# Rebalancing the engines of a 16-head graph-attention and layer-norm kernel: input low-part split moved to GpSimd, final normalisation moved to ScalarE, VectorE softmax chain interleaved, split window started earlier

A Trainium2 kernel in raw Bass, reviewed for correctness before it was run.

## The reference

~~~python
import numpy as np
import jax
import jax.numpy as jnp
def _softmax(x, axis=-1):
    return jax.nn.softmax(x, axis=axis)
def _gelu(x):
    return jax.nn.gelu(x, approximate=True)
def _silu(x):
    return jax.nn.silu(x)
def _sigmoid(x):
    return jax.nn.sigmoid(x)
def _layernorm(x, axis=-1, eps=1e-05):
    m = jnp.mean(x, axis=axis, keepdims=True)
    v = jnp.var(x, axis=axis, keepdims=True)
    return (x - m) / jnp.sqrt(v + eps)
def _scatter_add(tgt, idx, src, axis=0):
    return tgt.at[idx].add(src)
def _segment_sum(src, seg, n):
    return jax.ops.segment_sum(src, seg, n)
kernel_name = 'mk_adj_resnorm_d1_adj_r2_5a28fe'
def setup_inputs(seed: int=0):
    np.random.seed(seed)
    _w = jnp.asarray
    def _rec_inputs():
        import jax
        import jax.numpy as jnp
        _gk = jax.random.key(seed)
        x = 7.22e-05 + 1 * jax.random.normal(jax.random.fold_in(_gk, 1), (128, 128, 512), jnp.float32)
        _a = jax.random.bernoulli(jax.random.fold_in(_gk, 2), 0.125, (128, 128, 128))
        _a = jnp.logical_or(_a, jnp.swapaxes(_a, -1, -2))
        _a = jnp.logical_or(_a, jnp.eye(128, dtype=bool))
        _af = _a.astype(jnp.float32)
        _af = _af * jax.random.uniform(jax.random.fold_in(_gk, 3), (128, 128, 128), jnp.float32, 0.05, 4.42607)
        adj = _af
        return (x, adj)
    x, adj = _rec_inputs()
    def _L0_gnn_setup():
        import jax, jax.numpy as jnp
        import numpy as np
        NUM_HEADS = 16
        key = jax.random.key(seed)
        ks = jax.random.split(key, 7)
        B, N, D = (16, 256, 512)
        return {'x': jax.random.normal(ks[0], (B, N, D), dtype=jnp.float32), 'spatial_encoding': jax.random.normal(ks[1], (B, N, N), dtype=jnp.float32), 'edge_encoding': jax.random.normal(ks[2], (B, N, N), dtype=jnp.float32), 'Wq': jax.random.normal(ks[3], (D, D), dtype=jnp.float32) * D ** (-0.5), 'Wk': jax.random.normal(ks[4], (D, D), dtype=jnp.float32) * D ** (-0.5), 'Wv': jax.random.normal(ks[5], (D, D), dtype=jnp.float32) * D ** (-0.5), 'Wo': jax.random.normal(ks[6], (D, D), dtype=jnp.float32) * D ** (-0.5)}
    _L0_gnn_all = _L0_gnn_setup()
    _L0_gnn_in = {k: v for k, v in _L0_gnn_all.items() if k in ('Wq', 'Wk', 'Wv', 'Wo')}
    del _L0_gnn_all
    return {'x': x, 'adj': adj, 'L0_gnn_Wq': _L0_gnn_in['Wq'], 'L0_gnn_Wk': _L0_gnn_in['Wk'], 'L0_gnn_Wv': _L0_gnn_in['Wv'], 'L0_gnn_Wo': _L0_gnn_in['Wo']}
def reference(x, adj, L0_gnn_Wq, L0_gnn_Wk, L0_gnn_Wv, L0_gnn_Wo):
    import jax
    import jax.numpy as jnp
    def _L0_gnn_ref(x, spatial_encoding, edge_encoding, Wq, Wk, Wv, Wo):
        import jax, jax.numpy as jnp
        import numpy as np
        NUM_HEADS = 16
        B, N, D = x.shape
        H = NUM_HEADS
        hd = D // H
        scale = D ** (-0.5)
        def split_heads(t):
            return t.reshape(B, N, H, hd).transpose(0, 2, 1, 3)
        q = split_heads(x @ Wq.T)
        k = split_heads(x @ Wk.T)
        v = split_heads(x @ Wv.T)
        bias = (spatial_encoding + edge_encoding)[:, None]
        a = jnp.einsum('bhnd,bhmd->bhnm', q, k) * scale + bias
        row_nonzero = jnp.any(a != 0, axis=-1, keepdims=True)
        a = jnp.where(row_nonzero, a, -jnp.inf)
        p = jax.nn.softmax(a, axis=-1)
        p = jnp.where(jnp.isnan(p), 0.0, p)
        o = jnp.einsum('bhnm,bhmd->bhnd', p, v)
        o = o.transpose(0, 2, 1, 3).reshape(B, N, D)
        return o @ Wo.T
    x = _layernorm(x + _L0_gnn_ref(x, adj, adj, L0_gnn_Wq, L0_gnn_Wk, L0_gnn_Wv, L0_gnn_Wo), axis=-1)
    return x
_drawn_inputs = setup_inputs
def setup_inputs(seed=0):
    import zlib
    import numpy as np
    out = dict(_drawn_inputs(seed))
    spreads = {}
    factors = {}
    for name, (base, spread) in spreads.items():
        noise = np.random.default_rng([zlib.crc32(name.encode()), seed]).standard_normal(out[name].shape)
        drawn = base * np.exp(spread * noise) if base else spread * noise
        out[name] = jnp.asarray(drawn.astype(out[name].dtype))
    for name, factor in factors.items():
        out[name] = (out[name] * factor).astype(out[name].dtype)
    return out
~~~

## The kernel before

This version passed the check below.

~~~python
from contextlib import ExitStack
import concourse.bass as bass
from concourse import mybir
F32 = mybir.dt.float32
F32R = mybir.dt.float32r
ALU = mybir.AluOpType
ACT = mybir.ActivationFunctionType
AX = mybir.AxisListType
P = 128
GRAPHS = 128
NODES = 128
D = 512
HEADS = 16
HD = D // HEADS
CH = D // P
TILES = CH
TH = HEADS // TILES
GG = 4
GROUPS = GRAPHS // GG
SPG = TILES * GG
PAIR = 2
STEPS = PAIR * SPG
ITERS = GROUPS // PAIR
SCALE = float(D) ** -0.5
EPS = 1e-5
BIG = 3.0e38
INF = float("inf")
PLAN = [("q", 1, 0), ("v", 0, 1), ("v", 1, 1), ("k", 2, 0),
        ("q", 2, 0), ("o", 0, -1), ("o", 1, -1), ("k", 3, 0),
        ("q", 3, 0), ("o", 2, -1), ("o", 3, -1), ("k", 0, 1),
        ("q", 0, 1), ("v", 2, 1), ("v", 3, 1), ("k", 1, 1)]
FIRST = [("k", 0), ("q", 0), ("v", 0), ("v", 1), ("v", 2), ("v", 3), ("k", 1)]
ORDER = "kqvo"
WEIGHT = {"q": 0, "k": 1, "v": 2, "o": 3}
SPLIT_AT = 11
LN_LAG = 6
DRAIN = 10 + LN_LAG + 1
class Step:
    def __init__(self, m, r):
        self.m, self.r = m, r
        self.r16 = r % SPG
        self.par = (r // SPG) % PAIR
        self.t = self.r16 // GG
        self.i = r % GG
    def times(self, per, const):
        return self.m * per + const
    def _count(self, per, const, most):
        n = self.m * per + const
        if isinstance(self.m, int) and not 0 < n <= most:
            return None
        return n
    def quad(self, lag):
        return self._count(STEPS, self.r - lag + 1, GROUPS * SPG)
    def phase(self, lag):
        return self._count(PAIR * TILES, self.r // GG - lag + 1, GROUPS * TILES)
    def group(self, ahead):
        return self._count(PAIR, self.r // SPG + ahead + 1, GROUPS)
    def product(self, lag):
        r = self.r - lag
        kind, index, ahead = PLAN[r % SPG]
        g = r // SPG + ahead
        n = self._count(PAIR * GG, GG * g + index + 1, GRAPHS)
        return None if n is None else (kind, index, g % PAIR, n)
def o_slot(tile, par):
    return tile if tile or not par else TILES
def build(nc, xt_d, x_d, adj_d, wq_d, wk_d, wv_d, wo_d, out_d):
    ctx = ExitStack()
    with ctx:
        def sb(name, shape, dt=F32):
            return ctx.enter_context(nc.sbuf_tensor(name, shape, dt))
        def bank(name):
            return ctx.enter_context(nc.psum_tensor(name, [P, 512], F32))
        def sem(name):
            return ctx.enter_context(nc.semaphore(name))
        w_hi = sb("w_hi", [P, 4, CH, D], F32R)
        w_lo = sb("w_lo", [P, 4, CH, D], F32R)
        xt_raw = sb("xt_raw", [P, 2, 512])
        xt_hi = sb("xt_hi", [P, PAIR, CH, 512], F32R)
        xt_lo = sb("xt_lo", [P, PAIR, CH, 512], F32R)
        q_hi = sb("q_hi", [P, 2, 512], F32R)
        q_lo = sb("q_lo", [P, 2, 512], F32R)
        k_hi = sb("k_hi", [P, 512], F32R)
        k_lo = sb("k_lo", [P, 512], F32R)
        kd_hi = sb("kd_hi", [P, 2, GG, TH * NODES], F32R)
        kd_lo = sb("kd_lo", [P, 2, GG, TH * NODES], F32R)
        v_sb = sb("v_sb", [P, PAIR, GG, D])
        x_sb = sb("x_sb", [P, GG, D])
        adj_sb = sb("adj_sb", [P, PAIR, GG, NODES])
        neg_a = sb("neg_a", [P, 2, TH, NODES])
        e_sb = sb("e_sb", [P, 2, TH, NODES])
        e_t = sb("e_t", [P, 2, TH, NODES])
        o_hi = sb("o_hi", [P, TILES + 1, 512], F32R)
        o_lo = sb("o_lo", [P, TILES + 1, 512], F32R)
        ident = sb("ident", [P, P])
        constants = sb("constants", [P, 4])
        ones, eps, minus_half, one_and_half = (constants[:, c:c + 1] for c in range(4))
        neg_max = sb("neg_max", [P, 2, TH])
        neg_min = sb("neg_min", [P, 2, TH])
        sums = sb("sums", [P, 2, TH])
        recip = sb("recip", [P, 2, TH])
        abs_max = sb("abs_max", [P, 2, TH])
        nonzero = sb("nonzero", [P, 2, TH])
        r_inv = sb("r_inv", [P, 2, TH])
        ln_stats = sb("ln_stats", [P, 6])
        mean_var = sb("mean_var", [P, GG, 2])
        ln_tmp = sb("ln_tmp", [P, 6])
        rstd = sb("rstd", [P, GG])
        ps_w = [bank("ps_w0"), bank("ps_w1")]
        ps_s = [bank("ps_s0"), bank("ps_s1")]
        ps_t = [bank("ps_t0"), bank("ps_t1")]
        ps_o = [bank("ps_o0"), bank("ps_o1")]
        consts = sem("consts")
        CONSTS = 6
        zeroed = sem("zeroed")
        w_loaded = {(kind, c): sem(f"w{kind}_loaded{c}") for kind in ORDER for c in range(CH)}
        w_hi_done = sem("w_hi_done")
        w_lo_done = sem("w_lo_done")
        xt_staged = {(g, c): sem(f"xt_staged{g}{c}") for g in range(PAIR) for c in range(CH)}
        xt_loaded = [sem(f"xt_loaded{n}") for n in range(2)]
        x_loaded = sem("x_loaded")
        adj_loaded = [sem(f"adj_loaded{n}") for n in range(PAIR)]
        adj_done = sem("adj_done")
        xt_hi_done = sem("xt_hi_done")
        xt_lo_done = sem("xt_lo_done")
        made = {kind: sem(f"{kind}_made") for kind in "qkvo"}
        v_copied = sem("v_copied")
        q_hi_done = sem("q_hi_done")
        q_lo_done = sem("q_lo_done")
        k_hi_done = sem("k_hi_done")
        k_lo_done = sem("k_lo_done")
        kd_done = sem("kd_done")
        scores_done = sem("scores_done")
        biased = sem("biased")
        min_done = sem("min_done")
        exp_done = sem("exp_done")
        turned = sem("turned")
        turned_copied = sem("turned_copied")
        values_done = sem("values_done")
        abs_done = sem("abs_done")
        nonzero_done = sem("nonzero_done")
        recip_done = sem("recip_done")
        r_done = sem("r_done")
        normalised = sem("normalised")
        o_hi_done = sem("o_hi_done")
        o_lo_done = sem("o_lo_done")
        added = sem("added")
        stats_done = sem("stats_done")
        mean_done = sem("mean_done")
        pool_step = sem("pool_step")
        rstd_done = sem("rstd_done")
        normed = sem("normed")
        stored = sem("stored")
        def iterations(eng, step):
            for r in range(STEPS):
                step(Step(0, r))
            with eng.Fori(1, ITERS - 1) as m:
                for r in range(STEPS):
                    step(Step(m, r))
            for r in range(STEPS + DRAIN):
                step(Step(ITERS - 1, r))
        w_stage = {"k": v_sb[:, 1], "q": x_sb[:, :, :], "v": v_sb[:, 0], "o": v_sb[:, 1]}
        xt_stage = {(g, c): buffer[:, c % 2].rearrange("p a b -> p (a b)")
                    for g, c, buffer in ((0, 0, neg_a), (0, 1, neg_a), (0, 2, e_sb), (0, 3, e_sb), (1, 0, e_t), (1, 1, e_t))}
        xt_stage[1, 2] = xt_raw[:, 0, :]
        xt_stage[1, 3] = xt_raw[:, 1, :]
        block = ctx.enter_context(nc.Block())
        @block.sync
        def _(sp):
            def stage_w(kind, c):
                sp.dma_start(w_stage[kind][:, c], {"q": wq_d, "k": wk_d, "v": wv_d, "o": wo_d}[kind][:, c]
                             ).then_inc(w_loaded[kind, c], 16)
            def stage_chunk(g, c):
                sp.dma_start(xt_stage[g, c], xt_d[g, c]).then_inc(xt_staged[g, c], 16)
            for c in range(CH):
                stage_chunk(0, c)
                stage_w("k", c)
            for c in range(CH):
                stage_w("q", c)
            for c in range(CH):
                stage_w("v", c)
            sp.dma_start(adj_sb[:, 0], adj_d[0]).then_inc(adj_loaded[0], 16)
            for c in range(CH):
                stage_chunk(1, c)
            for c in range(CH):
                if c == 0:
                    sp.wait_ge(w_hi_done, CH)
                    sp.wait_ge(w_lo_done, CH)
                stage_w("o", c)
            def step(s):
                g = s.r // SPG
                for c in range(CH):
                    if s.r16 == (0 if c < 2 else SPLIT_AT + c - 1) and (n := s.group(2)) is not None:
                        before = s.times(PAIR * CH, CH * (g + 2) + c - 1)
                        sp.wait_ge(xt_hi_done, before)
                        sp.wait_ge(xt_lo_done, before)
                        sp.dma_start(xt_raw[:, c % 2, :], xt_d[n - 1, c]).then_inc(xt_loaded[c % 2], 16)
                if s.r16 == 0 and (n := s.group(1)) is not None:
                    if (n1 := s.quad(1)) is not None:
                        sp.wait_ge(biased, n1)
                    sp.dma_start(adj_sb[:, 1 - s.par], adj_d[n - 1]).then_inc(adj_loaded[1 - s.par], 16)
                if (p := s.product(LN_LAG)) is not None and p[0] == "o":
                    sp.wait_ge(normed, p[3])
                    sp.dma_start(out_d[s.times(PAIR, (s.r - LN_LAG) // SPG - 1), :, p[1], :],
                                 x_sb[:, p[1], :]).then_inc(stored, 16)
                if s.r16 == 1 and (n := s.group(-1)) is not None:
                    if s.group(-2) is not None:
                        sp.wait_ge(stored, s.times(16 * GG * PAIR, 16 * GG * (g - 1)))
                    sp.dma_start(x_sb[:, :, :], x_d[n - 1]).then_inc(x_loaded, 16)
            sp.wait_ge(w_hi_done, 2 * CH)
            sp.wait_ge(w_lo_done, 2 * CH)
            iterations(sp, step)
            sp.wait_ge(stored, 16 * GRAPHS)
        @block.gpsimd
        def _(pool):
            pool.memset(ident[:, :], 0.0).then_inc(consts, 1)
            pool.memset(ones, 1.0).then_inc(consts, 1)
            pool.memset(eps, EPS).then_inc(consts, 1)
            pool.memset(minus_half, -0.5).then_inc(consts, 1)
            pool.memset(one_and_half, 1.5).then_inc(consts, 1)
            pool.memset(kd_hi[:, :, :, :].bitcast(F32), 0.0).then_inc(zeroed, 1)
            pool.wait_ge(consts, 5)
            pool.affine_select(out=ident[:, :], in_=ident[:, :], compare_op=ALU.not_equal, fill=1.0,
                               base=0, pattern=[[-1, P]], channel_multiplier=1).then_inc(consts, 1)
            def spread(slot):
                for dense, diagonal in ((k_hi, kd_hi), (k_lo, kd_lo)):
                    for h in range(TH):
                        rows = slice(HD * h, HD * (h + 1))
                        out = diagonal[rows, slot, :, h * NODES:(h + 1) * NODES]
                        block = dense[rows, :].bitcast(F32).rearrange("p (g n) -> p g n", g=GG)
                        if dense is k_hi and h == 0:
                            pool.tensor_tensor(out, block, constants[rows, 0:1].unsqueeze(2).to_broadcast([HD, GG, NODES]),
                                               ALU.mult)
                        else:
                            last = pool.tensor_scalar(out, block, 1.0, 0.0, ALU.mult, ALU.add)
                last.then_inc(kd_done, 1)
            pool.wait_ge(zeroed, 2)
            pool.wait_ge(consts, CONSTS)
            pool.wait_ge(k_hi_done, 1)
            pool.wait_ge(k_lo_done, 1)
            spread(0)
            def latest(s, kind, lag):
                for more in range(lag, lag + 2 * SPG):
                    if (p := s.product(more)) is not None and p[0] == kind:
                        return p[3]
            def step(s):
                if (p := s.product(1)) is not None and p[0] == "k":
                    pool.wait_ge(k_hi_done, p[3])
                    pool.wait_ge(k_lo_done, p[3])
                    if (n1 := s.quad(1)) is not None:
                        pool.wait_ge(scores_done, n1)
                    if (n1 := latest(s, "o", 4)) is not None:
                        pool.wait_ge(rstd_done, n1)
                    spread(p[1] % 2)
                if (p := s.product(3)) is not None and p[0] == "o":
                    i = p[1]
                    ve, y, vy, vyy, half, rest = (ln_tmp[:, c:c + 1] for c in range(6))
                    before = GG * ((s.r - 3) // SPG - 1) + i
                    def own(c):
                        pool.wait_ge(pool_step, s.times(6 * PAIR * GG, 6 * before + c))
                    pool.wait_ge(kd_done, latest(s, "k", 1))
                    pool.wait_ge(mean_done, p[3])
                    pool.tensor_tensor(ve, mean_var[:, i, 1:2], eps, ALU.add).then_inc(pool_step, 1)
                    own(1)
                    pool.tensor_tensor(y, ve, minus_half, ALU.pow).then_inc(pool_step, 1)
                    own(2)
                    pool.tensor_tensor(vy, ve, y, ALU.mult).then_inc(pool_step, 1)
                    own(3)
                    pool.tensor_tensor(vyy, vy, y, ALU.mult).then_inc(pool_step, 1)
                    own(4)
                    pool.tensor_tensor(half, vyy, minus_half, ALU.mult).then_inc(pool_step, 1)
                    own(5)
                    pool.tensor_tensor(rest, half, one_and_half, ALU.add).then_inc(pool_step, 1)
                    own(6)
                    pool.tensor_tensor(rstd[:, i:i + 1], y, rest, ALU.mult).then_inc(rstd_done, 1)
            iterations(pool, step)
        @block.tensor
        def _(pe):
            def split_product(out, chunks, lhs_hi, lhs_lo, rhs_hi, rhs_lo, before=None):
                for c in range(chunks):
                    if before:
                        before(c)
                    pe.matmul(out, lhs_lo(c), rhs_hi(c), start=(c == 0), stop=False)
                    pe.matmul(out, lhs_hi(c), rhs_lo(c), start=False, stop=False)
                for c in range(chunks):
                    last = pe.matmul(out, lhs_hi(c), rhs_hi(c), start=False, stop=(c == chunks - 1))
                return last
            def weight_product(kind, index, par, out, before=None):
                w, cols = WEIGHT[kind], slice(index * P, (index + 1) * P)
                if kind in "qk":
                    last = split_product(out, CH, lambda c: w_hi[:, w, c, cols], lambda c: w_lo[:, w, c, cols],
                                         lambda c: xt_hi[:, par, c, :], lambda c: xt_lo[:, par, c, :], before)
                elif kind == "v":
                    last = split_product(out, CH, lambda c: xt_hi[:, par, c, cols], lambda c: xt_lo[:, par, c, cols],
                                         lambda c: w_hi[:, w, c, :], lambda c: w_lo[:, w, c, :], before)
                else:
                    last = split_product(out, CH, lambda c: o_hi[:, o_slot(c, par), cols],
                                         lambda c: o_lo[:, o_slot(c, par), cols],
                                         lambda c: w_hi[:, w, c, :], lambda c: w_lo[:, w, c, :], before)
                last.then_inc(made[kind], 1)
            released = {"v": v_copied, "k": k_lo_done, "q": q_lo_done, "o": added}
            for u, (kind, index) in enumerate(FIRST):
                def before(c):
                    n = CH * ORDER.index(kind) + c + 1
                    if kind == "k":
                        pe.wait_ge(xt_hi_done, c + 1)
                        pe.wait_ge(xt_lo_done, c + 1)
                    pe.wait_ge(w_hi_done, n)
                    pe.wait_ge(w_lo_done, n)
                if u >= 2:
                    k2, i2 = FIRST[u - 2]
                    pe.wait_ge(released[k2], i2 + 1)
                weight_product(kind, index, 0, ps_w[(u + 1) % 2][:, :], before if index == 0 else None)
            pe.wait_ge(consts, CONSTS)
            def step(s):
                b = s.r % 2
                if s.quad(0) is not None:
                    if s.i == 0:
                        pe.wait_ge(kd_done, s.phase(0))
                        pe.wait_ge(q_lo_done, s.phase(0))
                    if (n := s.quad(2)) is not None:
                        pe.wait_ge(biased, n)
                    slot, nodes = s.t % 2, slice(s.i * NODES, (s.i + 1) * NODES)
                    split_product(ps_s[b][:, :], 1, lambda c: q_hi[:, slot, nodes], lambda c: q_lo[:, slot, nodes],
                                  lambda c: kd_hi[:, slot, s.i, :], lambda c: kd_lo[:, slot, s.i, :]
                                  ).then_inc(scores_done, 1)
                if (n := s.quad(2)) is not None:
                    if (n4 := s.quad(4)) is not None:
                        pe.wait_ge(turned_copied, n4)
                    pe.wait_ge(normalised, n)
                    for h in range(TH):
                        last = pe.transpose(ps_t[b][:, h * P:(h + 1) * P], e_sb[:, b, h, :], ident[:, :])
                    last.then_inc(turned, 1)
                if (p := s.product(0)) is not None:
                    kind, index, par, n = p
                    for lag in range(2, SPG, 2):
                        if (p2 := s.product(lag)) is not None:
                            pe.wait_ge(released[p2[0]], p2[3])
                            break
                    if kind == "v" and index == 0:
                        pe.wait_ge(xt_hi_done, s.times(PAIR * CH, CH * (s.r // SPG + 2)))
                        pe.wait_ge(xt_lo_done, s.times(PAIR * CH, CH * (s.r // SPG + 2)))
                    if kind == "o" and index == 0:
                        if not isinstance(s.m, int) or s.m == 0:
                            pe.wait_ge(w_hi_done, 4 * CH)
                            pe.wait_ge(w_lo_done, 4 * CH)
                        pe.wait_ge(o_hi_done, s.times(PAIR * TILES, TILES * (s.r // SPG)))
                        pe.wait_ge(o_lo_done, s.times(PAIR * TILES, TILES * (s.r // SPG)))
                    weight_product(kind, index, par, ps_w[b][:, :])
                if (n := s.quad(2)) is not None:
                    r2 = s.r - 2
                    par, t, i = (r2 // SPG) % PAIR, (r2 % SPG) // GG, r2 % GG
                    if r2 % SPG < GG:
                        pe.wait_ge(v_copied, s.times(PAIR * GG, GG * (r2 // SPG) + i + 1))
                    if i == 0 and (n1 := s.phase(2)) is not None:
                        pe.wait_ge(o_lo_done, n1)
                    pe.wait_ge(turned_copied, n)
                    for h in range(TH):
                        cols = slice((TH * t + h) * HD, (TH * t + h + 1) * HD)
                        last = pe.matmul(ps_o[(r2 // GG) % 2][HD * h:HD * (h + 1), i * P:(i + 1) * P], v_sb[:, par, i, cols],
                                         e_t[:, b, h, :], start=True, stop=True)
                    last.then_inc(values_done, 1)
            iterations(pe, step)
        @block.scalar
        def _(act):
            def copy(out, in_, scale=1.0):
                return act.activation(out, in_, ACT.Copy, scale=scale)
            def take(kind, index, par, n, in_, later):
                act.wait_ge(made[kind], n)
                if kind == "v":
                    copy(v_sb[:, par, index, :], in_).then_inc(v_copied, 1)
                elif kind == "q":
                    copy(q_hi[:, index % 2, :], in_, SCALE).then_inc(q_hi_done, 1)
                elif kind == "k":
                    if later:
                        act.wait_ge(kd_done, n - 1)
                    copy(k_hi[:, :], in_).then_inc(k_hi_done, 1)
            def weight_hi(kind, c):
                act.wait_ge(w_loaded[kind, c], 16)
                copy(w_hi[:, WEIGHT[kind], c, :], w_stage[kind][:, c]).then_inc(w_hi_done, 1)
            def staged_hi(g, c):
                act.wait_ge(xt_staged[g, c], 16)
                copy(xt_hi[:, g, c, :], xt_stage[g, c]).then_inc(xt_hi_done, 1)
            def first(u):
                kind, index = FIRST[u]
                take(kind, index, 0, index + 1, ps_w[(u + 1) % 2][:, :], False)
            for c in range(CH):
                staged_hi(0, c)
                weight_hi("k", c)
            for c in range(CH):
                weight_hi("q", c)
            first(0)
            for c in range(CH):
                weight_hi("v", c)
            first(1)
            first(2)
            for c in range(CH):
                staged_hi(1, c)
            first(3)
            for c in range(CH):
                weight_hi("o", c)
            first(4)
            first(5)
            def step(s):
                b = s.r % 2
                if (p := s.product(1)) is not None and p[0] != "o":
                    kind, index, par, n = p
                    if isinstance(s.m, int) and s.m == 0 and (kind, par, index) == ("v", 1, 0):
                        act.wait_ge(w_lo_done, 4 * CH)
                    take(kind, index, par, n, ps_w[1 - b][:, :], True)
                if (n := s.quad(2)) is not None:
                    if (n4 := s.quad(4)) is not None:
                        act.wait_ge(values_done, n4)
                    act.wait_ge(turned, n)
                    copy(e_t[:, b].rearrange("p a b -> p (a b)"), ps_t[b][:, :]).then_inc(turned_copied, 1)
                if (n := s.quad(0)) is not None:
                    if (n2 := s.quad(2)) is not None:
                        act.wait_ge(turned, n2)
                    act.wait_ge(biased, n)
                    for h in range(TH):
                        last = act.activation(e_sb[:, b, h, :], neg_a[:, b, h, :], ACT.Exp, scale=-1.0,
                                              bias=neg_max[:, b, h:h + 1],
                                              accum_out=sums[:, b, h:h + 1])
                    last.then_inc(exp_done, 1)
                c = s.r16 - SPLIT_AT
                if 0 <= c < CH and s.group(2) is not None:
                    g = s.r // SPG
                    if c == 0:
                        act.wait_ge(made["q"], s.times(PAIR * TILES, TILES * (g + 1)))
                    act.wait_ge(xt_loaded[c % 2], s.times(16 * PAIR * 2, 16 * (2 * g + c // 2 + 1)))
                    copy(xt_hi[:, s.par, c, :], xt_raw[:, c % 2, :]).then_inc(xt_hi_done, 1)
                if s.i == 2 and (n := s.phase(1)) is not None:
                    f = s.r // GG - 1
                    g, t = f // TILES, f % TILES
                    free = s._count(PAIR * GG, GG * (g if t else g - 1), GRAPHS)
                    if free is not None:
                        act.wait_ge(made["o"], free)
                    act.wait_ge(values_done, s.quad(3))
                    copy(o_hi[:, o_slot(t, g % PAIR), :], ps_o[f % 2][:, :]).then_inc(o_hi_done, 1)
            iterations(act, step)
        @block.vector
        def _(dve):
            def rest(out, whole, hi):
                return dve.tensor_tensor(out, whole, hi.bitcast(F32), ALU.subtract)
            def x_lo(par, c, n, whole):
                dve.wait_ge(xt_hi_done, n)
                rest(xt_lo[:, par, c, :], whole, xt_hi[:, par, c, :]).then_inc(xt_lo_done, 1)
            def double_adj(par):
                adj = adj_sb[:, par].rearrange("p a b -> p (a b)")
                dve.tensor_scalar(adj, adj, 2.0, None, ALU.mult).then_inc(adj_done, 1)
            def take_lo(kind, index, n, in_, later):
                if kind == "q":
                    dve.wait_ge(q_hi_done, n)
                    dve.scalar_tensor_tensor(out=q_lo[:, index % 2, :], in0=in_, scalar=SCALE,
                                             in1=q_hi[:, index % 2, :].bitcast(F32), op0=ALU.mult,
                                             op1=ALU.subtract).then_inc(q_lo_done, 1)
                elif kind == "k":
                    if later:
                        dve.wait_ge(kd_done, n - 1)
                    dve.wait_ge(k_hi_done, n)
                    rest(k_lo[:, :], in_, k_hi[:, :]).then_inc(k_lo_done, 1)
            def weight_lo(kind, c):
                dve.wait_ge(w_hi_done, CH * ORDER.index(kind) + c + 1)
                w = WEIGHT[kind]
                rest(w_lo[:, w, c, :], w_stage[kind][:, c], w_hi[:, w, c, :]).then_inc(w_lo_done, 1)
            dve.memset(kd_lo[:, :, :, :].bitcast(F32), 0.0).then_inc(zeroed, 1)
            for c in range(CH):
                x_lo(0, c, c + 1, xt_stage[0, c])
                weight_lo("k", c)
            for c in range(CH):
                weight_lo("q", c)
            take_lo("k", 0, 1, ps_w[1][:, :], False)
            for c in range(CH):
                weight_lo("v", c)
            take_lo("q", 0, 1, ps_w[0][:, :], False)
            for c in range(CH):
                x_lo(1, c, CH + c + 1, xt_stage[1, c])
            for c in range(CH):
                weight_lo("o", c)
            dve.wait_ge(adj_loaded[0], 16)
            double_adj(0)
            def step(s):
                b = s.r % 2
                g = s.r // SPG
                c = s.r16 - SPLIT_AT - 1
                if 0 <= c < CH and s.group(2) is not None:
                    x_lo(s.par, c, s.times(PAIR * CH, CH * (g + 2) + c + 1), xt_raw[:, c % 2, :])
                if s.i == 3 and (n := s.phase(1)) is not None:
                    f = s.r // GG - 1
                    slot = o_slot(f % TILES, (f // TILES) % PAIR)
                    dve.wait_ge(o_hi_done, n)
                    rest(o_lo[:, slot, :], ps_o[f % 2][:, :], o_hi[:, slot, :]).then_inc(o_lo_done, 1)
                if (n := s.quad(0)) is not None:
                    dve.wait_ge(scores_done, n)
                    if s.r16 == 0:
                        dve.wait_ge(adj_done, s.group(0))
                    if (n2 := s.quad(2)) is not None:
                        dve.wait_ge(exp_done, n2)
                aggr = (p := s.product(3)) is not None and p[0] == "o"
                if aggr:
                    dve.wait_ge(stats_done, p[3])
                a = 1 - b
                if (n := s.quad(1)) is not None:
                    if (n3 := s.quad(3)) is not None:
                        dve.wait_ge(abs_done, n3)
                    dve.wait_ge(biased, n)
                    dve.tensor_reduce(neg_min[:, a], neg_a[:, a], AX.X, ALU.max).then_inc(min_done, 1)
                    if (n3 := s.quad(3)) is not None:
                        dve.wait_ge(r_done, n3)
                    dve.wait_ge(exp_done, n)
                    dve.reciprocal(recip[:, a], sums[:, a]).then_inc(recip_done, 1)
                    if (n3 := s.quad(3)) is not None:
                        dve.wait_ge(nonzero_done, n3)
                    dve.wait_ge(min_done, n)
                    dve.scalar_tensor_tensor(out=abs_max[:, a], in0=neg_max[:, a], scalar=-1.0, in1=neg_min[:, a],
                                             op0=ALU.mult, op1=ALU.max).then_inc(abs_done, 1)
                if aggr:
                    dve.bn_aggr(mean_var[:, p[1], :], ln_stats[:, :]).then_inc(mean_done, 1)
                def bias(h):
                    return dve.tensor_tensor_reduce(
                        out=neg_a[:, b, h, :], in0=ps_s[b][:, h * NODES:(h + 1) * NODES],
                        in1=adj_sb[:, s.par, s.i, :], scale=-1.0, scalar=INF, op0=ALU.add, op1=ALU.min,
                        accum_out=neg_max[:, b, h:h + 1])
                if s.quad(0) is not None:
                    bias(0)
                    bias(1)
                if (n := s.quad(1)) is not None:
                    dve.wait_ge(abs_done, n)
                    dve.tensor_scalar(nonzero[:, a], abs_max[:, a], 0.0, None, ALU.is_gt).then_inc(nonzero_done, 1)
                if s.quad(0) is not None:
                    bias(2)
                    bias(3).then_inc(biased, 1)
                if (n := s.quad(1)) is not None:
                    if (n3 := s.quad(3)) is not None:
                        dve.wait_ge(normalised, n3)
                    dve.wait_ge(nonzero_done, n)
                    dve.wait_ge(recip_done, n)
                    dve.scalar_tensor_tensor(out=r_inv[:, a], in0=recip[:, a], scalar=0.0, in1=nonzero[:, a],
                                             op0=ALU.max, op1=ALU.mult).then_inc(r_done, 1)
                    dve.wait_ge(r_done, n)
                    dve.scalar_tensor_tensor(out=e_sb[:, a], in0=e_sb[:, a], scalar=BIG,
                                             in1=r_inv[:, a].unsqueeze(2).to_broadcast([P, TH, NODES]),
                                             op0=ALU.min, op1=ALU.mult).then_inc(normalised, 1)
                if (p := s.product(1)) is not None:
                    kind, index, par, n = p
                    if kind == "o":
                        if index == 0:
                            dve.wait_ge(x_loaded, s.times(16 * PAIR, 16 * ((s.r - 1) // SPG)))
                        dve.wait_ge(made["o"], n)
                        row = x_sb[:, index, :]
                        dve.tensor_tensor(row, ps_w[1 - b][:, :], row, ALU.add).then_inc(added, 1)
                    else:
                        take_lo(kind, index, n, ps_w[1 - b][:, :], True)
                if (p := s.product(2)) is not None and p[0] == "o":
                    n = p[3]
                    dve.wait_ge(added, n)
                    if not (isinstance(n, int) and n == 1):
                        dve.wait_ge(mean_done, n - 1)
                    dve.bn_stats(ln_stats[:, :], x_sb[:, p[1], :]).then_inc(stats_done, 1)
                if (p := s.product(LN_LAG)) is not None and p[0] == "o":
                    dve.wait_ge(rstd_done, p[3])
                    row = x_sb[:, p[1], :]
                    dve.tensor_scalar(row, row, mean_var[:, p[1], 0:1], rstd[:, p[1]:p[1] + 1], ALU.subtract,
                                      ALU.mult).then_inc(normed, 1)
                if s.r16 == SPLIT_AT and s.group(1) is not None:
                    dve.wait_ge(adj_loaded[1 - s.par], s.times(16, 16 * (s.par + 1)))
                    double_adj(1 - s.par)
            iterations(dve, step)
def kernel(x, adj, L0_gnn_Wq, L0_gnn_Wk, L0_gnn_Wv, L0_gnn_Wo):
    import numpy as np
    import concourse.bacc as bacc
    from concourse.bass_utils import run_bass_kernel_spmd
    x, adj = np.asarray(x), np.asarray(adj)
    def turned(w):
        return np.ascontiguousarray(np.asarray(w).T.reshape(CH, P, D).transpose(1, 0, 2))
    xg = x.reshape(GROUPS, GG, NODES, D)
    arrays = {
        "xt": np.ascontiguousarray(xg.reshape(GROUPS, GG * NODES, CH, P).transpose(0, 2, 3, 1)),
        "x": np.ascontiguousarray(xg.transpose(0, 2, 1, 3)),
        "adj": np.ascontiguousarray(adj.reshape(GROUPS, GG, NODES, NODES).transpose(0, 2, 1, 3)),
        "wq": turned(L0_gnn_Wq),
        "wk": turned(L0_gnn_Wk),
        "wv": turned(L0_gnn_Wv),
        "wo": turned(L0_gnn_Wo),
    }
    nc = bacc.Bacc("TRN2", target_bir_lowering=False, num_devices=1)
    aps = [nc.dram_tensor(name, a.shape, F32, kind="ExternalInput").ap() for name, a in arrays.items()]
    out = nc.dram_tensor("out", [GROUPS, NODES, GG, D], F32, kind="ExternalOutput").ap()
    build(nc, *aps, out)
    r = run_bass_kernel_spmd(nc, [arrays], core_ids=[0])
    got = r.results[0]["out"]
    return np.ascontiguousarray(got.transpose(0, 2, 1, 3)).reshape(GRAPHS, NODES, D)
~~~

## The change

The change takes work off VectorE. The low part of each transposed input chunk is now computed on GpSimd, and the closing layer-norm scale and shift becomes one ScalarE Identity activation using `rstd` and a new per-row `shift = -mean * rstd`. On VectorE the four bias instructions are interleaved with the short softmax statistics so that each dependent pair has other work between it. The input split starts two steps earlier, right after the last product that reads the old chunk.

~~~diff
--- before.py
+++ after.py
@@ -31,9 +31,9 @@
         ("q", 0, 1), ("v", 2, 1), ("v", 3, 1), ("k", 1, 1)]
 FIRST = [("k", 0), ("q", 0), ("v", 0), ("v", 1), ("v", 2), ("v", 3), ("k", 1)]
 ORDER = "kqvo"
 WEIGHT = {"q": 0, "k": 1, "v": 2, "o": 3}
-SPLIT_AT = 11
+SPLIT_AT = 9
 LN_LAG = 6
 DRAIN = 10 + LN_LAG + 1
 class Step:
     def __init__(self, m, r):
@@ -91,10 +91,10 @@
         e_t = sb("e_t", [P, 2, TH, NODES])
         o_hi = sb("o_hi", [P, TILES + 1, 512], F32R)
         o_lo = sb("o_lo", [P, TILES + 1, 512], F32R)
         ident = sb("ident", [P, P])
-        constants = sb("constants", [P, 4])
-        ones, eps, minus_half, one_and_half = (constants[:, c:c + 1] for c in range(4))
+        constants = sb("constants", [P, 5])
+        ones, eps, minus_half, one_and_half, minus_one = (constants[:, c:c + 1] for c in range(5))
         neg_max = sb("neg_max", [P, 2, TH])
         neg_min = sb("neg_min", [P, 2, TH])
         sums = sb("sums", [P, 2, TH])
         recip = sb("recip", [P, 2, TH])
@@ -102,16 +102,17 @@
         nonzero = sb("nonzero", [P, 2, TH])
         r_inv = sb("r_inv", [P, 2, TH])
         ln_stats = sb("ln_stats", [P, 6])
         mean_var = sb("mean_var", [P, GG, 2])
-        ln_tmp = sb("ln_tmp", [P, 6])
+        ln_tmp = sb("ln_tmp", [P, 7])
         rstd = sb("rstd", [P, GG])
+        shift = sb("shift", [P, GG])
         ps_w = [bank("ps_w0"), bank("ps_w1")]
         ps_s = [bank("ps_s0"), bank("ps_s1")]
         ps_t = [bank("ps_t0"), bank("ps_t1")]
         ps_o = [bank("ps_o0"), bank("ps_o1")]
         consts = sem("consts")
-        CONSTS = 6
+        CONSTS = 7
         zeroed = sem("zeroed")
         w_loaded = {(kind, c): sem(f"w{kind}_loaded{c}") for kind in ORDER for c in range(CH)}
         w_hi_done = sem("w_hi_done")
         w_lo_done = sem("w_lo_done")
@@ -216,10 +217,11 @@
             pool.memset(ones, 1.0).then_inc(consts, 1)
             pool.memset(eps, EPS).then_inc(consts, 1)
             pool.memset(minus_half, -0.5).then_inc(consts, 1)
             pool.memset(one_and_half, 1.5).then_inc(consts, 1)
+            pool.memset(minus_one, -1.0).then_inc(consts, 1)
             pool.memset(kd_hi[:, :, :, :].bitcast(F32), 0.0).then_inc(zeroed, 1)
-            pool.wait_ge(consts, 5)
+            pool.wait_ge(consts, 6)
             pool.affine_select(out=ident[:, :], in_=ident[:, :], compare_op=ALU.not_equal, fill=1.0,
                                base=0, pattern=[[-1, P]], channel_multiplier=1).then_inc(consts, 1)
             def spread(slot):
                 for dense, diagonal in ((k_hi, kd_hi), (k_lo, kd_lo)):
@@ -242,37 +244,54 @@
                 for more in range(lag, lag + 2 * SPG):
                     if (p := s.product(more)) is not None and p[0] == kind:
                         return p[3]
             def step(s):
+                g = s.r // SPG
+                def min_count(const):
+                    n = s.times(PAIR * CH, const)
+                    return min(n, CH * GROUPS) if isinstance(n, int) else n
+                c = s.r16 - SPLIT_AT - 1
+                if 0 <= c < CH and s.group(2) is not None:
+                    n = s.times(PAIR * CH, CH * (g + 2) + c + 1)
+                    pool.wait_ge(kd_done, latest(s, "k", 2))
+                    pool.wait_ge(xt_hi_done, n)
+                    pool.tensor_tensor(xt_lo[:, s.par, c, :], xt_raw[:, c % 2, :],
+                                       xt_hi[:, s.par, c, :].bitcast(F32), ALU.subtract).then_inc(xt_lo_done, 1)
                 if (p := s.product(1)) is not None and p[0] == "k":
                     pool.wait_ge(k_hi_done, p[3])
                     pool.wait_ge(k_lo_done, p[3])
                     if (n1 := s.quad(1)) is not None:
                         pool.wait_ge(scores_done, n1)
+                    pool.wait_ge(xt_lo_done, min_count(CH * (g + 2) + (3 if s.r16 == 12 else 0)))
                     if (n1 := latest(s, "o", 4)) is not None:
                         pool.wait_ge(rstd_done, n1)
                     spread(p[1] % 2)
                 if (p := s.product(3)) is not None and p[0] == "o":
                     i = p[1]
-                    ve, y, vy, vyy, half, rest = (ln_tmp[:, c:c + 1] for c in range(6))
+                    ve, minus_mean, y, vy, vyy, half, rest = (ln_tmp[:, c:c + 1] for c in range(7))
                     before = GG * ((s.r - 3) // SPG - 1) + i
                     def own(c):
-                        pool.wait_ge(pool_step, s.times(6 * PAIR * GG, 6 * before + c))
+                        pool.wait_ge(pool_step, s.times(8 * PAIR * GG, 8 * before + c))
                     pool.wait_ge(kd_done, latest(s, "k", 1))
+                    if not (isinstance(p[3], int) and p[3] == 1):
+                        pool.wait_ge(rstd_done, p[3] - 1)
                     pool.wait_ge(mean_done, p[3])
                     pool.tensor_tensor(ve, mean_var[:, i, 1:2], eps, ALU.add).then_inc(pool_step, 1)
+                    pool.tensor_tensor(minus_mean, mean_var[:, i, 0:1], minus_one, ALU.mult).then_inc(pool_step, 1)
                     own(1)
                     pool.tensor_tensor(y, ve, minus_half, ALU.pow).then_inc(pool_step, 1)
-                    own(2)
+                    own(3)
                     pool.tensor_tensor(vy, ve, y, ALU.mult).then_inc(pool_step, 1)
-                    own(3)
+                    own(4)
                     pool.tensor_tensor(vyy, vy, y, ALU.mult).then_inc(pool_step, 1)
-                    own(4)
+                    own(5)
                     pool.tensor_tensor(half, vyy, minus_half, ALU.mult).then_inc(pool_step, 1)
-                    own(5)
+                    own(6)
                     pool.tensor_tensor(rest, half, one_and_half, ALU.add).then_inc(pool_step, 1)
-                    own(6)
-                    pool.tensor_tensor(rstd[:, i:i + 1], y, rest, ALU.mult).then_inc(rstd_done, 1)
+                    own(7)
+                    pool.tensor_tensor(rstd[:, i:i + 1], y, rest, ALU.mult).then_inc(pool_step, 1)
+                    own(8)
+                    pool.tensor_tensor(shift[:, i:i + 1], minus_mean, rstd[:, i:i + 1], ALU.mult).then_inc(rstd_done, 1)
             iterations(pool, step)
         @block.tensor
         def _(pe):
             def split_product(out, chunks, lhs_hi, lhs_lo, rhs_hi, rhs_lo, before=None):
@@ -435,8 +454,13 @@
                     if free is not None:
                         act.wait_ge(made["o"], free)
                     act.wait_ge(values_done, s.quad(3))
                     copy(o_hi[:, o_slot(t, g % PAIR), :], ps_o[f % 2][:, :]).then_inc(o_hi_done, 1)
+                if (p := s.product(LN_LAG)) is not None and p[0] == "o":
+                    act.wait_ge(rstd_done, p[3])
+                    row = x_sb[:, p[1], :]
+                    act.activation(row, row, ACT.Identity, scale=rstd[:, p[1]:p[1] + 1],
+                                   bias=shift[:, p[1]:p[1] + 1]).then_inc(normed, 1)
             iterations(act, step)
         @block.vector
         def _(dve):
             def rest(out, whole, hi):
@@ -480,11 +504,8 @@
             double_adj(0)
             def step(s):
                 b = s.r % 2
                 g = s.r // SPG
-                c = s.r16 - SPLIT_AT - 1
-                if 0 <= c < CH and s.group(2) is not None:
-                    x_lo(s.par, c, s.times(PAIR * CH, CH * (g + 2) + c + 1), xt_raw[:, c % 2, :])
                 if s.i == 3 and (n := s.phase(1)) is not None:
                     f = s.r // GG - 1
                     slot = o_slot(f % TILES, (f // TILES) % PAIR)
                     dve.wait_ge(o_hi_done, n)
@@ -498,45 +519,50 @@
                 aggr = (p := s.product(3)) is not None and p[0] == "o"
                 if aggr:
                     dve.wait_ge(stats_done, p[3])
                 a = 1 - b
-                if (n := s.quad(1)) is not None:
-                    if (n3 := s.quad(3)) is not None:
-                        dve.wait_ge(abs_done, n3)
-                    dve.wait_ge(biased, n)
-                    dve.tensor_reduce(neg_min[:, a], neg_a[:, a], AX.X, ALU.max).then_inc(min_done, 1)
-                    if (n3 := s.quad(3)) is not None:
-                        dve.wait_ge(r_done, n3)
-                    dve.wait_ge(exp_done, n)
-                    dve.reciprocal(recip[:, a], sums[:, a]).then_inc(recip_done, 1)
-                    if (n3 := s.quad(3)) is not None:
-                        dve.wait_ge(nonzero_done, n3)
-                    dve.wait_ge(min_done, n)
-                    dve.scalar_tensor_tensor(out=abs_max[:, a], in0=neg_max[:, a], scalar=-1.0, in1=neg_min[:, a],
-                                             op0=ALU.mult, op1=ALU.max).then_inc(abs_done, 1)
-                if aggr:
-                    dve.bn_aggr(mean_var[:, p[1], :], ln_stats[:, :]).then_inc(mean_done, 1)
                 def bias(h):
                     return dve.tensor_tensor_reduce(
                         out=neg_a[:, b, h, :], in0=ps_s[b][:, h * NODES:(h + 1) * NODES],
                         in1=adj_sb[:, s.par, s.i, :], scale=-1.0, scalar=INF, op0=ALU.add, op1=ALU.min,
                         accum_out=neg_max[:, b, h:h + 1])
+                if (n := s.quad(1)) is not None:
+                    n3 = s.quad(3)
+                    if n3 is not None:
+                        dve.wait_ge(abs_done, n3)
+                    dve.wait_ge(biased, n)
+                    dve.tensor_reduce(neg_min[:, a], neg_a[:, a], AX.X, ALU.max).then_inc(min_done, 1)
+                    if n3 is not None:
+                        dve.wait_ge(r_done, n3)
+                    dve.wait_ge(exp_done, n)
+                    dve.reciprocal(recip[:, a], sums[:, a]).then_inc(recip_done, 1)
                 if s.quad(0) is not None:
                     bias(0)
+                if aggr:
+                    dve.bn_aggr(mean_var[:, p[1], :], ln_stats[:, :]).then_inc(mean_done, 1)
+                if (n := s.quad(1)) is not None:
+                    if n3 is not None:
+                        dve.wait_ge(nonzero_done, n3)
+                    dve.wait_ge(min_done, n)
+                    dve.scalar_tensor_tensor(out=abs_max[:, a], in0=neg_max[:, a], scalar=-1.0, in1=neg_min[:, a],
+                                             op0=ALU.mult, op1=ALU.max).then_inc(abs_done, 1)
+                if s.quad(0) is not None:
                     bias(1)
                 if (n := s.quad(1)) is not None:
                     dve.wait_ge(abs_done, n)
                     dve.tensor_scalar(nonzero[:, a], abs_max[:, a], 0.0, None, ALU.is_gt).then_inc(nonzero_done, 1)
                 if s.quad(0) is not None:
                     bias(2)
-                    bias(3).then_inc(biased, 1)
                 if (n := s.quad(1)) is not None:
-                    if (n3 := s.quad(3)) is not None:
+                    if n3 is not None:
                         dve.wait_ge(normalised, n3)
                     dve.wait_ge(nonzero_done, n)
                     dve.wait_ge(recip_done, n)
                     dve.scalar_tensor_tensor(out=r_inv[:, a], in0=recip[:, a], scalar=0.0, in1=nonzero[:, a],
                                              op0=ALU.max, op1=ALU.mult).then_inc(r_done, 1)
+                if s.quad(0) is not None:
+                    bias(3).then_inc(biased, 1)
+                if (n := s.quad(1)) is not None:
                     dve.wait_ge(r_done, n)
                     dve.scalar_tensor_tensor(out=e_sb[:, a], in0=e_sb[:, a], scalar=BIG,
                                              in1=r_inv[:, a].unsqueeze(2).to_broadcast([P, TH, NODES]),
                                              op0=ALU.min, op1=ALU.mult).then_inc(normalised, 1)
@@ -555,13 +581,8 @@
                     dve.wait_ge(added, n)
                     if not (isinstance(n, int) and n == 1):
                         dve.wait_ge(mean_done, n - 1)
                     dve.bn_stats(ln_stats[:, :], x_sb[:, p[1], :]).then_inc(stats_done, 1)
-                if (p := s.product(LN_LAG)) is not None and p[0] == "o":
-                    dve.wait_ge(rstd_done, p[3])
-                    row = x_sb[:, p[1], :]
-                    dve.tensor_scalar(row, row, mean_var[:, p[1], 0:1], rstd[:, p[1]:p[1] + 1], ALU.subtract,
-                                      ALU.mult).then_inc(normed, 1)
                 if s.r16 == SPLIT_AT and s.group(1) is not None:
                     dve.wait_ge(adj_loaded[1 - s.par], s.times(16, 16 * (s.par + 1)))
                     double_adj(1 - s.par)
             iterations(dve, step)
~~~

## The check

The check is the build for the chip, then a run in the instruction-level simulator with its race detector on. The run must end, and the outputs must be finite and agree with the reference within bounds. The ways it can end:

A. it passes
B. a data race: two accesses to the same memory (SBUF, PSUM or DRAM) that nothing orders, a PSUM bank conflict among them
C. a semaphore race: a wait that different increments can meet, or an increment or clear that is not ordered with a wait and can change what the wait sees
D. deadlock or hang: instructions wait on each other for ever, whether the build finds the cycle, the simulator stops, or the run times out
E. NaN or inf turns up in an output or on the way
F. wrong values: finite, but they differ from the reference by more than the check allows
G. a read of memory that was never written or still holds another tile's data, or an access out of bounds
H. the build refuses the kernel: no space, an operand or instruction that the hardware rules do not allow, or a check of the builder such as low-precision accumulation
I. the chip stops the program with an error

## The review, before the run

**Earlier split (`SPLIT_AT = 9`).** ScalarE writes `xt_hi[:, par, c]` at r16 = 9..12 and GpSimd writes `xt_lo` at 10..13. The last reader of that parity is q3 at r16 = 8. The v, k0, q0 and k1 products after it carry ahead = 1 and use the other parity. `act.wait_ge(made["q"], ... TILES * (g + 1))` is exactly q3's count, and GpSimd inherits the order through `xt_hi_done`. Safe.

**`xt_raw` reuse.** SP loads chunks 2 and 3 at r16 = 10 and 11, waiting for both done counts to reach CH*(g+2)+1 and +2. Those are the chunk 0 and 1 splits (ScalarE steps 9 and 10, GpSimd steps 10 and 11). ScalarE needs the chunks at steps 11 and 12. No cycle: SP issues chunk 3 before its step-11 `normed` wait.

**`xt_lo_done` has two incrementers.** VectorE makes the first 8. GpSimd's ninth needs `xt_hi_done` ≥ 9, and ScalarE reaches that only after `biased`, past VectorE's preamble. GpSimd has also waited for 8 itself before its step-0 spread. Ordered.

**GpSimd self-waits.**
- Before a spread, `min_count` asks for CH*(g+2), plus 3 at r16 = 12; chunk 2 was issued earlier in that step.
- For m = 14, g = 1 this is 112 + 15 = 127 of 128. For m = 15 it is clamped to 128.
- `latest(s, "k", 2)` names k3 at steps 10–12 and k0 at step 13, each already spread.

**`pool_step`.** There are eight increments per row and the waits use `8 * PAIR * GG` and `8 * before + c`. `y` waits 1, `vy` 3, `vyy` 4, `half` 5, `rest` 6, `rstd` 7 and `shift` 8; each names its producer. `own(1)` runs with two increments in flight from one engine. That needs in-order completion on GpSimd, which the passing version already assumed: only the last of eight spread instructions signals `kd_done`. The new `rstd_done, p[3] - 1` wait covers rewriting `minus_mean` after the previous `shift` read it.

**Final normalisation on ScalarE.** It waits `rstd_done`, which `shift` now raises, so both pointer operands are ready. `bn_stats` precedes it through stats, mean and rstd. SP waits `normed` before the store, and the reload waits `stored`. VectorE no longer waits `rstd_done`, but its next `mean_var` write comes after `x_loaded`, which comes after every store of the previous group. Rewriting `rstd` and `shift` follows `mean_done` on the same chain.

**Deadlock.** ScalarE waits for o0..o3 at steps 11, 12, 15 and 0. GpSimd makes them at 8, 9, 12 and 13. The work queued ahead of those needs ScalarE and VectorE no later than steps 12–13. The drain ends at r = 48, exactly o3 of the last group plus 6.

**VectorE reorder.**
- `bias` writes parity b, while the statistics touch parity a.
- `abs_max` waits `min_done`, `r_inv` waits `nonzero_done` and `recip_done`, and the `e_sb` multiply waits `r_done`.
- The old-reader waits on `n3` are kept.
- PE still waits `biased` from `bias(3)`, after all four reads of `ps_s[b]`, so there is no bank conflict.
- `p` survives to `bn_aggr`, because only `n` and `n3` are reassigned in between.

**`double_adj` at step 9.** The matrix is requested at step 0, `adj_loaded` is waited on, and the parity being doubled is idle.

**Constants.** Six memsets, wait 6, then `affine_select` makes 7 = `CONSTS`.

**Build.** SBUF is about 209,770 bytes per partition, against about 208 KiB. The Trainium skill's "ScalarE: Activation LUTs" allows per-partition pointer operands for both scale and bias and lists identity as filler in every table set. GpSimd already wrote F32R from `tensor_tensor` in the spread.

**Numerics.** `x*rstd - mean*rstd` with a small mean matches the old form to rounding. `xt_lo` is the same fp32 subtraction. All new columns are written before they are read.

The place that deserves the least trust is GpSimd's back-to-back `ve` and `minus_mean` increments under `own(1)`. Next is the second incrementer of `xt_lo_done`.

A 0.82, B 0.05, C 0.04, D 0.03, E 0.01, F 0.02, G 0.01, H 0.02, I 0.00

Forecast: A.

## The result

The version passed the check.

## An earlier try

An earlier version of this change failed with a data race:

~~~text
RaceCondition: Single-core race (core 0)
WRITE(ln_tmp) without proper synchronization with prior op READ(ln_tmp) which is Pool instruction #90, but this WRITE is only synchronized with Pool instructions through #89.
Prior Instruction I-468 :  PL TensorTensor wait:S[pool_step]>=8 out=[dt.float32@shift_set:[[4, 128], [1, 1]]] in=[dt.float32@ln_tmp_set+1:[[7, 128], [1, 1]], dt.float32@rstd_set:[[4, 128], [1, 1]]] op=AluOpType.mult  update:S[rstd_done]++1
Current Instruction I-472 :  PL TensorTensor out=[dt.float32@ln_tmp_set+1:[[7, 128], [1, 1]]] in=[dt.float32@mean_var_set+2:[[8, 128], [1, 1]], dt.float32@constants_set+4:[[5, 128], [1, 1]]] op=AluOpType.mult  update:S[pool_step]++1
~~~

From that version to this one:

~~~diff
--- before.py
+++ after.py
@@ -272,6 +272,8 @@
                     def own(c):
                         pool.wait_ge(pool_step, s.times(8 * PAIR * GG, 8 * before + c))
                     pool.wait_ge(kd_done, latest(s, "k", 1))
+                    if not (isinstance(p[3], int) and p[3] == 1):
+                        pool.wait_ge(rstd_done, p[3] - 1)
                     pool.wait_ge(mean_done, p[3])
                     pool.tensor_tensor(ve, mean_var[:, i, 1:2], eps, ALU.add).then_inc(pool_step, 1)
                     pool.tensor_tensor(minus_mean, mean_var[:, i, 0:1], minus_one, ALU.mult).then_inc(pool_step, 1)
~~~

## Which parts matter

Each of these was run through the same check:

- the change without its part at lines 256 to 486 (from `ve, y, vy, vyy, half, rest = (ln_tmp[:, c:c + 1] for c in range(6))`) of the kernel before: failed with a data race ("RaceCondition: Single-core race (core 0) / WRITE(xt_lo) without proper synchronization with prior op WRITE(xt_lo) which is DVE instruction #171, but this WRITE is only synchronized with DVE instructions through #167. / Prior Instruction I-5741 : DVE TensorTensor wait:S[xt_hi_done]>=9 out=[dt.float32r@xt_lo_set:[[4096, 128], [1, 512]]] in=[dt.float32@xt_raw_set:[[1024, 128], [1, 512]], dt.float32@xt_hi_set:[[4096, 128], [1, 512]]] op=AluOpType.subtract  update:S[xt_lo_done]++1")
- the change without its part at lines 502 to 525 (from `if (n := s.quad(1)) is not None:`) of the kernel before: passed the check

## Why

**The rewrite of `minus_mean`.** This place is decided by a run. The layer-norm scratch `ln_tmp` is one set of columns used for every row. The last reader of `minus_mean` is the `shift` instruction, which raises `rstd_done` and not `pool_step`. The only waits on its own work inside the chain are `own(...)` on `pool_step`, and the last of them, `own(8)`, covers the `rstd` instruction before it.

The earlier try lacked the added wait and stopped there. Its report shows `shift` waiting for `pool_step` at 8, which is the first row: `8 * before + c` with `before` 0 and `c` 8. The racing write reads `mean_var_set+2`, which is the mean of row 1. Those rows are handled at r16 = 8 and 9, and no spread with its `rstd_done` wait falls between them. The write was covered "through #89", one instruction short of `shift`.

The fix is `pool.wait_ge(rstd_done, p[3] - 1)`, skipped only for the very first row, where no earlier reader exists.

The version before the change needed no such wait, although its last instruction also read a scratch column, `y`. There the next row rewrote `y` only after `own(1)`, a wait on `ve`, which is issued after that read. The new `minus_mean` stands before `own(1)`, so it lost that cover.

**One writer for each `xt_lo` chunk.** In the loop GpSimd writes the low part, and VectorE's step no longer does. The run with lines 256 to 486 left out kept VectorE's write beside GpSimd's, and it failed with a race on `xt_lo`. The prior write there is the VectorE one behind `xt_hi_done` at 9, the first chunk split in the loop. That run shows that the two halves of the move belong together. It stopped at that race, so it does not test the normalisation move.

The remaining order of `xt_lo` comes from reading. ScalarE waits for `made["q"]` before rewriting `xt_hi`, and GpSimd waits for `xt_hi_done`, so the products that read the old chunk are finished. GpSimd's first spread in the loop waits for `xt_lo_done` at 8, which is every `xt_lo` write of the VectorE preamble.

**GpSimd waiting on its own queue.** At r16 = 12 the code order is chunk 2's split, then the spread of k0, then row 2 of the layer norm. The split waits for `latest(s, "k", 2)`, which names k3, already spread at r16 = 8. With lag 1 it would name k0, whose spread stands later in the same queue, and GpSimd would wait for itself (not run). The spread waits for `xt_lo_done` at CH*(g+2)+3, and the third of those is the chunk issued just before it. A 4 there would ask for chunk 3, issued only at r16 = 13 (not run).

**The renumbered `own` waits.** `ve` and `minus_mean` raise the count by two before `y`, so `vy` must wait for 3. Keeping the old 2 would let `minus_mean` stand in for `y` (not run).

**Normalisation on ScalarE.** `rstd_done` is now raised by `shift`, so both pointer operands exist when `act.wait_ge(rstd_done, p[3])` passes. The store waits for `normed`, and the next group's row waits for `x_loaded`, which follows `stored`.

**VectorE reorder.** With lines 502 to 525 left out the kernel still passed, so that part of the interleaving does not carry correctness. The later move of `bias(3)` behind `r_inv` was not removed separately.

The runs do not settle whether each remaining wait is needed; those arguments rest on the code.

## On a chip

The pass says nothing about speed: the Trainium skill's "GPSIMD Engine Reference" puts two-input elementwise work on GpSimd at about half VectorE's rate and says that it contends with VectorE instructions that have two SBUF inputs, so whether moving the `xt_lo` split there gains time is open. That `own(1)` is met by `ve` and not by `minus_mean` needs completions in issue order, which the TensorE skill page's statement that GpSimd is strict FIFO per core supports; nothing shown ran on a chip.

## The review in hindsight

The forecast was right. The step that decided it is "The new `rstd_done, p[3] - 1` wait covers rewriting `minus_mean` after the previous `shift` read it." The earlier try failed with a race at exactly that pair, so this one sentence separates the passing version from the failing one.

The sentence does not say why the wait is necessary: the old chain's last reader was protected by the later `own(1)`, while `minus_mean` is written ahead of it. The review placed its least trust on the `ve` and `minus_mean` increments under `own(1)`, a question of completion order. The run-proven weak point shares only the `minus_mean` line with it, as a buffer rewritten while its last reader, `shift`, was unwaited.

"`latest(s, "k", 2)` names k3 at steps 10–12 and k0 at step 13, each already spread" closed the self-wait with step numbers that check out. So did the clamp to 128 and the drain ending at r = 48.

## What to carry to other kernels

When a chain on one engine gains an instruction, look at the last reader of each scratch column and ask which later wait covers it before the next trip rewrites that column. A write placed ahead of the chain's first self-wait loses the cover that its neighbours behind that wait have, and a final instruction that signals a different semaphore is outside the chain's own count. When work moves between engines, check that the old writer is gone in the same change, since two writes of the same bytes that nothing orders race even if both compute the same values.
